# A change to a kernel

A Trainium2 kernel in raw Bass. Each change is traced through the code before it is run; then its result is given, and at the end why.

## The inputs

The reference program's inputs, by name, type and shape:

~~~text
L0_attn_hidden_states: float32 [8, 2048, 256]
L0_attn_in_proj_w: float32 [1024, 256]
L0_attn_conv1d_w: float32 [512, 4]
L0_attn_conv1d_b: float32 [512]
L0_attn_x_proj_w: float32 [48, 512]
L0_attn_dt_proj_w: float32 [512, 16]
L0_attn_dt_proj_b: float32 [512]
L0_attn_A_log: float32 [512, 16]
L0_attn_D_param: float32 [512]
L0_attn_out_proj_w: float32 [256, 512]
L0_ffn_gate_w: float32 [8, 256]
L0_ffn_ln_w: float32 [256]
L0_ffn_ln_b: float32 [256]
L0_ffn_fc1s: float32 [8, 1024, 256]
L0_ffn_b1s: float32 [8, 1024]
L0_ffn_fc2s: float32 [8, 256, 1024]
L0_ffn_b2s: float32 [8, 256]
~~~

## The kernel

This version passes the check below. Parts that the changes do not touch are left out, as marked.

~~~python
from contextlib import ExitStack
import concourse.bass as bass
from concourse import mybir
F32 = mybir.dt.float32
BF16 = mybir.dt.bfloat16
I32 = mybir.dt.int32
ALU = mybir.AluOpType
ACT = mybir.ActivationFunctionType
AX = mybir.AxisListType
P = 128
CH = 512
NB = CH // P
LN_EPS = 1e-5
class Alloc:
    def __init__(self, nc, ctx):
        self.nc, self.ctx = nc, ctx
    def sb(self, name, shape, dt=F32):
        return self.ctx.enter_context(self.nc.sbuf_tensor(name, shape, dt))
    def ps(self, name, shape, dt=F32):
        return self.ctx.enter_context(self.nc.psum_tensor(name, shape, dt))
    def sem(self, name):
        return self.ctx.enter_context(self.nc.semaphore(name))
# ... lines 23 to 99 left out
def stage1(nc, d, n_chunks, per_batch):
    DT, NS = 4, 16
# ... lines 102 to 105 left out
    with ExitStack() as ctx:
# ... lines 107 to 118 left out
        half = a.sb("half", [P, NB])
# ... lines 120 to 131 left out
        acc = [a.sb(f"acc{i}", [P, NB, 512]) for i in range(2)]
        pair = [a.sb(f"pair{i}", [P, NB, 512]) for i in range(2)]
        g = a.sb("g", [P, DT, CH])
        xres = d["xres"]
        stats = a.sb("stats", [P, NB, 6])
        mv = a.sb("mv", [P, NB, 2])
        ve = a.sb("ve", [P, NB])
        nmean = a.sb("nmean", [P, NB])
        rstd = a.sb("rstd", [P, NB])
        shift = a.sb("shift", [P, NB])
# ... lines 142 to 152 left out
        S = a.sem
        act_passed = S("act_passed")
        te_passed, dve_passed, sp_passed, pool_passed = S("te_passed"), S("dve_passed"), S("sp_passed"), S("pool_passed")
# ... lines 156 to 165 left out
        du_ok, gated, var_ok, rstd_ok = S("du_steps"), S("gated"), S("variance_ready"), S("rstd_ready")
        stats_ok, normed = S("stats_steps"), S("x1_ready")
        shift_ok = S("shift_ready")
# ... lines 169 to 208 left out
        with nc.Block() as block:
            @block.sync
            def _(sp):
# ... lines 212 to 251 left out
                def rows(t, c):
# ... lines 253 to 284 left out
            def _(pool):
# ... lines 286 to 310 left out
                def rstd_and_shift(c):
                    pool.wait_ge(stats_ok, 2 * (c - 1))
                    pool.sem_inc(pool_passed, 1)
                    pool.tensor_scalar(ve[:], mv[:, :, 1], LN_EPS, None, ALU.add).then_inc(var_ok, 1)
                    pool.tensor_scalar(nmean[:], mv[:, :, 0], -1.0, None, ALU.mult).then_inc(var_ok, 1)
                    pool.wait_ge(var_ok, 2 * (c - 1))
                    pool.tensor_tensor(rstd[:], ve[:], half[:], ALU.pow).then_inc(rstd_ok, 1)
                    pool.wait_ge(rstd_ok, c - 1)
                    pool.tensor_tensor(shift[:], nmean[:], rstd[:], ALU.mult).then_inc(shift_ok, 1)
# ... lines 320 to 330 left out
                    pool.tensor_tensor(d["scores"][:, bass.ds(r * NB, NB), :], lg[:],
                                       ssum[:].unsqueeze(2).to_broadcast([P, NB, 8]), ALU.mult).then_inc(sm, 1)
# ... lines 333 to 394 left out
            def _(act):
# ... lines 396 to 402 left out
                def decay(c, q, n, dt):
# ... lines 404 to 410 left out
                    act.activation(da[DA_SLOT[m]][:], dl[q][:, dt, :], ACT.Exp,
                                   scale=negA[:, dt, n:n + 1]).then_inc(exp_done, 1)
# ... lines 413 to 426 left out
                def evacuate(kind, i, c, q):
# ... lines 428 to 440 left out
                    elif kind == "C":
                        act.activation(dl[q][:, i, :], bank[:], ACT.Identity,
                                       bias=vecs[:, 0, i:i + 1]).then_inc(done, 1)
# ... lines 444 to 461 left out
                    elif kind == "D":
# ... lines 463 to 465 left out
                        act.activation(du[q][:, i, :], bank[:], ACT.Relu,
                                       bias=vecs[:, 1, i:i + 1]).then_inc(done, 1)
# ... lines 468 to 491 left out
                def other(what, i, c, q):
# ... lines 493 to 502 left out
                    elif what == "norm":
                        if i == 0:
                            act.wait_ge(shift_ok, c - 1)
                        done = act.activation(xres[:, i, :], xres[:, i, :], ACT.Identity,
                                              bias=shift[:, i:i + 1], scale=rstd[:, i:i + 1])
# ... lines 508 to 558 left out
                for b in range(2):
                    act.activation(xres[:, b, :], x_end[:, b, :], ACT.Identity, bias=shift[:, b:b + 1],
                                   scale=rstd[:, b:b + 1]).then_inc(norm_act, 1)
# ... lines 562 to 566 left out
            def _(te):
# ... lines 568 to 750 left out
            def _(dve):
# ... lines 752 to 776 left out
                def scan_tile(c, pos, n, dt):
                    unit = c * NS + n
# ... lines 779 to 917 left out
                    dve.tensor_tensor(d["scores"][:, (n_chunks - 2) * NB:n_chunks * NB, :], lg_end,
                                      ssum_end.unsqueeze(2).to_broadcast(each), ALU.mult).then_inc(sm_end, 1)
# ... lines 920 to 947 left out
def stage2(nc, d, n_tok):
    E, G = 8, 16
    SL = n_tok // (G * P)
    J = SL * P
    K = n_tok // E
    BITS, UPPER, TRY = 30, 14, 3
    HI = 1
    STEPS = BITS // 2
    with ExitStack() as ctx:
# ... lines 957 to 965 left out
        before = a.sb("groups_before", [P, P])
# ... lines 967 to 996 left out
        passed = a.sem("passed2")
# ... lines 998 to 1000 left out
        view = d["scores"].rearrange("p (g s) e -> p s e g", s=SL)
        with nc.Block() as block:
            @block.sync
            def _(sp):
                sp.dma_start(d["x1s"][:, 256:264].rearrange("(b p) e -> p b e", p=P), d["scores"]).then_inc(stored, 16)
                sp.wait_ge(stored, 16)
                sp.wait_ge(d["x1_out"], 16 * n_tok // CH)
                sp.wait_ge(d["x2_out"], 16 * n_tok // CH)
            @block.gpsimd
            def _(pool):
# ... lines 1011 to 1047 left out
            def _(act):
                halves = sc[:].bitcast(BF16).rearrange("p (j two) -> p j two", two=2)
                for h in range(2):
                    act.wait_ge(sc_ok, h + 1)
                    act.copy(sc_upper[:, h * 512:(h + 1) * 512], halves[:, h * 512:(h + 1) * 512, 1]).then_inc(upper_ok, 1)
            @block.tensor
            def _(te):
                for s in range(SL):
                    te.wait_ge(packed_ok, s // 4 + 1)
                    te.transpose(big[s // 4][:, (s % 4) * P:(s % 4 + 1) * P], packed[:, s, :], ident[:]
                                 ).then_inc(turned, 1)
                te.wait_ge(mats, 1)
                for i in range(STEPS):
                    for t in range(TRY):
                        te.wait_ge(compared, i * TRY + t + 1)
                        for s in range(SL):
                            last = te.matmul(cols[:, t, :], over[t][:, s * P:(s + 1) * P], own[:],
                                             start=s == 0, stop=s == SL - 1)
                    last.then_inc(col_ok, 1)
                    te.wait_ge(col_out, i + 1)
                    if i == 0:
                        te.wait_ge(spread_ok, 2)
                    for e in range(E):
                        last = te.matmul(reach[:], spread[:, e, :], col_cnt[:, :, e], start=e == 0, stop=e == E - 1)
                    last.then_inc(reached, 1)
                te.wait_ge(chain, 1)
                te.wait_ge(mats, 2)
                te.matmul(tot[:, 1:2], same[:], cnt[:], start=True, stop=True).then_inc(sums, 1)
                te.wait_ge(chain, 3)
                te.matmul(tot[:, 2:3], before[:], run[:, J - 1:J], start=True, stop=True).then_inc(sums, 1)
                te.wait_ge(chain, 7)
                te.matmul(tot[:, 3:4], before[:], pos[:, J - 1:J], start=True, stop=True).then_inc(sums, 1)
                te.wait_ge(chain, 9)
                for s in range(SL):
                    te.transpose(big[s // 4][:, (s % 4) * P:(s % 4 + 1) * P], run[:, s * P:(s + 1) * P], ident[:]
                                 ).then_inc(back, 1)
            @block.vector
            def _(dve):
                for h in range(2):
                    half = packed[:, 4 * h:4 * h + 4, :].rearrange("p s (e g) -> p s e g", e=E)
# ... lines 1088 to 1096 left out
                for i in range(STEPS):
                    now, nxt = best[i % 2], best[1 - i % 2]
                    scores = sc_upper if 2 * i + 2 <= UPPER else sc
# ... lines 1100 to 1125 left out
                dve.tensor_tensor_scan(run[:], ones[:], eq[:], 0.0, ALU.mult, ALU.add).then_inc(chain, 1)
                dve.wait_ge(sums, 2)
                dve.tensor_scalar(lim[:], tot[:, 1:2], -1.0, float(K), ALU.mult, ALU.add).then_inc(chain, 1)
# ... lines 1129 to 1131 left out
                dve.scalar_tensor_tensor(eq[:], run[:], lim[:], eq[:], ALU.is_le, ALU.mult).then_inc(chain, 1)
                dve.wait_ge(chain, 6)
                dve.tensor_tensor_scan(pos[:], eq[:], gt[:], 0.0, ALU.add, ALU.add).then_inc(chain, 1)
# ... lines 1135 to 1137 left out
                dve.sem_inc(passed, 1)
                dve.wait_ge(chosen_ok, 1)
                dve.scalar_tensor_tensor(run[:], pos[:], off[:], chosen[:], ALU.add, ALU.mult).then_inc(chain, 1)
# ... lines 1141 to 1148 left out
                for table, digit in ((d["lo"], part), (d["hi"], slot)):
                    dve.tensor_copy(table.rearrange("p e s g -> p s e g"),
                                    digit[:].rearrange("p (s e g) -> p s e g", s=SL, e=E)).then_inc(chain, 1)
                dve.wait_ge(chain, 14)
def stage3(nc, d, n_tok):
    E, G = 8, 16
    SL = n_tok // (G * P)
    K = n_tok // E
    NT = K // P
    NG = NT // 4
    FM = 8
    HR = 4
    OH = 4
    FR = mybir.dt.float32r
    assert NG == 4 and SL == 8
# ... lines 1164 to 1170 stand in the diff
        w2h = [a.sb(f"w2_upper{i}", [P, FM, 256], FR) for i in range(2)]
        w2l = [a.sb(f"w2_rest{i}", [P, FM, 256], FR) for i in range(2)]
        b1 = [a.sb(f"b1_{i}", [P, FM]) for i in range(2)]
        b2 = a.sb("b2", [P, E, 256])
# ... lines 1175 to 1181 stand in the diff
        xn = a.sb("xn", [P, 4, 256])
        stats = a.sb("stats3", [P, 4, 6])
        mv = a.sb("mv3", [P, 4, 2])
        ve = a.sb("ve3", [P, 4])
        nmean = a.sb("nmean3", [P, 4])
        rstd = a.sb("rstd3", [P, 4])
        shift = a.sb("shift3", [P, 4])
        yt, yth, ytl = a.sb("yt", [P, 2, 512]), a.sb("yt_upper", [P, 2, 512], FR), a.sb("yt_rest", [P, 2, 512], FR)
        hraw = a.sb("hraw", [P, HR, 512])
        hbh, hbl = a.sb("hidden_upper", [P, FM, 512], FR), a.sb("hidden_rest", [P, FM, 512], FR)
        ot = [a.sb(f"ot{i}", [P, 4, 256]) for i in range(2)]
        tp = [a.ps(f"tp{i}", [P, 512]) for i in range(2)]
        f1 = [a.ps(f"f1_{i}", [P, 512]) for i in range(2)]
        f2 = [a.ps(f"f2_{i}", [P, 512]) for i in range(2)]
# ... lines 1196 to 1201 stand in the diff
        gathered = [S(f"rows_gathered{t}") for t in range(NG)]
        added = [S(f"rows_added{t}") for t in range(NG)]
        st, var_ok, rstd_ok, xn_ok = S("stats3_steps"), S("variance3"), S("rstd3_ready"), S("xn_ready")
        shift_ok, first_issued = S("shift3_ready"), S("first_gathers_issued")
        first_var, xn_dve, yt_dve = S("first_variance"), S("first_xn_by_dve"), S("first_yt_by_dve")
        tp_ok, yt_ok = S("turned3"), S("yt_ready")
        f1_ok, gelu_ok, f2_ok = S("fc1_done"), S("gelu_done"), S("fc2_done")
        idxf_ok = S("idxf_ready")
# ... lines 1210 to 1215 stand in the diff
            return h_rest, grp * FM + m + 1
        def rest_of_hidden(eng, m, grp):
            eng.wait_ge(gelu_ok, grp * FM + m + 1)
            eng.tensor_tensor(hbl[:, m, :], hraw[:, m % HR, :], hbh[:, m, :].bitcast(F32),
                              ALU.subtract).then_inc(h_rest, 1)
        def flat(t):
            return t[:].rearrange("p k f -> p (k f)")
        with nc.Block() as block:
            def run(prologue, step):
                prologue()
                for e in range(E):
                    for t in range(NG):
                        step(e, t, e % 2, e < E - 1, e < E - 2, min(3, (E - e) * NG - 1 - t))
            @block.sync
            def _(sp):
                def load_weights(e, which):
                    if e > 0:
                        sp.wait_ge(w_rest, 2 * e + which)
                    src = d[("w1", "w2")[which]][bass.ds(e, 1)].rearrange("a p k f -> p (a k f)")
                    sp.dma_start(raw_weights(e, which), src).then_inc(w_in[which], 16)
                def load_bias(e, p):
                    sp.dma_start(b1[p][:], d["b1"][bass.ds(e, 1)].rearrange("a p k -> p (a k)")).then_inc(b1_in[p], 16)
                def prologue():
                    load_weights(0, 0)
                    load_weights(0, 1)
                    sp.dma_start(ln[:], d["ln"]).then_inc(small_in, 16)
# ... lines 1242 to 1249 stand in the diff
                        sp.wait_ge(f2_ok, e * NT + 4)
                        load_bias(e + 1, 1 - p)
                    if t == 1:
                        load_weights(e + 1, 1)
                run(prologue, step)
            @block.gpsimd
            def _(pool):
                pool.memset(half[:], -0.5).then_inc(made, 1)
                pool.wait_ge(made, 1)
                def gather(e, t, p):
                    grp = e * NG + t
                    if t == 0:
                        pool.wait_ge(idx_ok, e + 1)
                    if e > 0:
                        pool.wait_ge(ot_ok, grp - 3)
                    pool.sem_inc(pool_passed, 1)
                    for b in range(4):
                        pool.indirect_dma_start(
                            out=xg[t][:, b, :], out_offset=None, in_=d["x1s"],
                            in_offset=bass.IndirectOffsetOnAxis(ap=idx[p][:, 4 * t + b:4 * t + b + 1], axis=0),
                        ).then_inc(gathered[t], 16)
                def rstd_and_shift(grp):
                    pool.wait_ge(st, 2 * grp + 2)
                    pool.sem_inc(pool_passed, 1)
                    pool.wait_ge(shift_ok, grp)
                    pool.tensor_scalar(ve[:], mv[:, :, 1], LN_EPS, None, ALU.add).then_inc(var_ok, 1)
                    pool.tensor_scalar(nmean[:], mv[:, :, 0], -1.0, None, ALU.mult).then_inc(var_ok, 1)
# ... lines 1277 to 1283 stand in the diff
                    pool.wait_ge(ot_ok, e * NG + t + 1)
                    if t == 0 and e > 0:
                        for k in range(NG):
                            pool.wait_ge(added[k], 64 * e)
                    pool.sem_inc(pool_passed, 1)
                    for b in range(4):
                        pool.indirect_dma_start(
                            out=d["acc"], out_offset=bass.IndirectOffsetOnAxis(
                                ap=idx[p][:, 4 * t + b:4 * t + b + 1], axis=0),
                            in_=ot[t % 2][:, b, :], in_offset=None, compute_op=ALU.add).then_inc(added[t], 16)
                def prologue():
                    gather(0, 0, 0)
                    pool.memset(nmean[:], 0.0).then_inc(first_issued, 1)
# ... lines 1297 to 1306 stand in the diff
                    elif e > 0:
                        scatter(e - 1, NG - 1, 1 - p)
                    if ahead >= 2:
                        rstd_and_shift(grp + 2)
                    if ahead >= 3:
                        if t == 0:
                            gather(e, t + 3, p)
# ... lines 1314 to 1322 stand in the diff
                def normalise(grp, r):
                    act.wait_ge(shift_ok, grp + 1)
                    if grp > 0:
                        act.wait_ge(tp_ok, 2 * grp)
                    for b in range(4):
                        last = act.activation(xn[:, b, :], xg[r][:, b, 0:256], ACT.Identity,
                                              bias=shift[:, b:b + 1], scale=rstd[:, b:b + 1])
                    last.then_inc(xn_ok, 1)
                def turn_out(grp):
                    for k in range(2):
# ... lines 1333 to 1335 left out
                        for out in (yt, yth):
                            last = act.activation(out[:, k, :], tp[k][:], ACT.Identity, bias=ln[:, 1, k:k + 1],
                                                  scale=ln[:, 0, k:k + 1])
                        last.then_inc(yt_ok, 1)
                def step(e, t, p, following, later, ahead):
# ... lines 1341 to 1343 left out
                    for m in range(FM):
                        act.wait_ge(f1_ok, grp * FM + m + 1)
                        if m == 0 and grp > 0:
                            act.wait_ge(f2_ok, grp * 4)
                        if m == 0 and grp == 0:
                            act.wait_ge(w_rest, 2)
                        if m >= HR or grp > 0:
                            s, v = rest_done((m - HR) % FM, grp if m >= HR else grp - 1)
                            act.wait_ge(s, v)
                        for out in (hraw[:, m % HR, :], hbh[:, m, :]):
                            last = act.activation(out, f1[m % 2][:], ACT.Gelu_apprx_tanh, bias=b1[p][:, m:m + 1])
                        last.then_inc(gelu_ok, 1)
                        if m == 1 and grp == 0:
                            normalise(1, 1)
                    if ahead >= 1:
# ... lines 1359 to 1364 stand in the diff
                        act.copy(flat((w1h, w2h)[which][0]), raw_weights(0, which)).then_inc(w_upper, 1)
                    act.wait_ge(shift_ok, 1)
                    for b in range(2):
                        last = act.activation(xn[:, b, :], xg[0][:, b, 0:256], ACT.Identity,
                                              bias=shift[:, b:b + 1], scale=rstd[:, b:b + 1])
                    last.then_inc(xn_ok, 1)
                    act.wait_ge(small_in, 32)
                    for k in range(2):
# ... lines 1373 to 1376 left out
                        act.activation(yth[:, k, :], tp[k][:], ACT.Identity, bias=ln[:, 1, k:k + 1],
                                       scale=ln[:, 0, k:k + 1]).then_inc(yt_ok, 1)
                run(prologue, step)
            @block.tensor
            def _(te):
                def token_list(e, slabs):
                    for s in slabs:
                        te.wait_ge(oh_ok, e * SL + s + 1)
# ... lines 1385 to 1390 left out
                        last.then_inc(oh_used, 1)
                def turn(grp):
                    te.wait_ge(xn_ok, grp + 1)
# ... lines 1394 to 1406 left out
                def step(e, t, p, following, later, ahead):
# ... lines 1408 to 1429 left out
                    if t == 0:
                        te.wait_ge(w_rest, 2 * e + 2)
                        te.sem_inc(pe_passed, 1)
                    for b in range(4):
                        if grp > 0 and b % 2 == 0:
                            te.wait_ge(biased, 2 * (grp - 1) + b // 2 + 1)
                        rows = slice(b * P, (b + 1) * P)
                        out = f2[b // 2][:, (b % 2) * 256:(b % 2 + 1) * 256]
                        for m in range(FM):
                            if b == 0:
                                te.wait_ge(gelu_ok, grp * FM + m + 1)
# ... lines 1441 to 1448 left out
                        last.then_inc(f2_ok, 1)
                run(prologue, step)
            @block.vector
            def _(dve):
                def list_rhs(e):
                    hi = d["hi"][:, e].rearrange("p s (g two) -> p (s g) two", two=2)
                    wide = [P, SL * G // 2, 16, 2]
                    found = isin[:].rearrange("p s g t two -> p (s g) t two")
                    named = rhs[:].rearrange("p s g a t two -> p (s g) a t two")
                    if e > 0:
                        dve.wait_ge(oh_used, e * SL)
                        dve.wait_ge(rhs_ok, 3 * e)
                    dve.tensor_tensor(found, hi.unsqueeze(2).to_broadcast(wide),
                                      count_hi.unsqueeze(1).to_broadcast(wide), ALU.is_equal).then_inc(rhs_ok, 1)
                    dve.wait_ge(rhs_ok, 3 * e + 1)
                    numbers = blk.rearrange("p s (g two) -> p (s g) two", two=2)
                    dve.tensor_tensor(named[:, :, 0], found, numbers.unsqueeze(2).to_broadcast(wide),
                                      ALU.mult).then_inc(rhs_ok, 1)
                    dve.tensor_scalar(named[:, :, 1], found, pid[:, 0:1], None, ALU.mult).then_inc(rhs_ok, 1)
                def list_onehot(e, s):
# ... lines 1469 to 1475 stand in the diff
                    dve.wait_ge(oh_used, (e + 1) * SL)
                    dve.tensor_copy(idxf[:], lists[:, 16:32]).then_inc(idxf_ok, 1)
                    dve.wait_ge(idxf_ok, e + 1)
                    if e > 1:
                        for k in range(NG):
                            dve.wait_ge(added[k], 64 * (e - 1))
                    dve.scalar_tensor_tensor(idx[p][:], lists[:, 0:16], float(P), idxf[:], ALU.mult, ALU.add
                                             ).then_inc(idx_ok, 1)
                def row_stats(grp, e, r):
                    dve.wait_ge(gathered[r], 64 * (e + 1))
                    for b in range(4):
                        last = dve.bn_stats(stats[:, b, :], xg[r][:, b, 0:256])
                    last.then_inc(st, 1)
                def variance(grp):
                    if grp > 0:
                        dve.wait_ge(shift_ok, grp)
                    dve.wait_ge(st, 2 * grp + 1)
                    dve.sem_inc(dve_passed, 1)
                    for b in range(4):
                        last = dve.bn_aggr(mv[:, b, :], stats[:, b, :])
                    last.then_inc(st, 1)
                def split_weights(e, p, which):
# ... lines 1498 to 1503 left out
                    dve.tensor_tensor(flat((w1l, w2l)[which][p]), raw, upper.bitcast(F32), ALU.subtract
                                      ).then_inc(w_rest, 1)
                def rest_of_input(grp):
                    for k in range(2):
                        dve.wait_ge(yt_ok, 2 * grp + k + 1)
                        dve.tensor_tensor(ytl[:, k, :], yt[:, k, :], yth[:, k, :].bitcast(F32), ALU.subtract
                                          ).then_inc(yt_rest, 1)
                def prologue():
# ... lines 1512 to 1519 left out
                    dve.wait_ge(st, 2)
                    dve.tensor_scalar(ve[:], mv[:, :, 1], LN_EPS, None, ALU.add).then_inc(first_var, 1)
                    dve.wait_ge(rstd_ok, 1)
                    dve.scalar_tensor_tensor(shift[:], mv[:, :, 0], -1.0, rstd[:], ALU.mult, ALU.mult
                                             ).then_inc(shift_ok, 1)
                    dve.wait_ge(shift_ok, 1)
                    for b in range(2, 4):
                        last = dve.tensor_scalar(xn[:, b, :], xg[0][:, b, 0:256], rstd[:, b:b + 1], shift[:, b:b + 1],
                                                 ALU.mult, ALU.add)
# ... lines 1529 to 1531 left out
                    for k in (1, 0):
# ... lines 1533 to 1535 left out
                            dve.wait_ge(yt_ok, 1)
                        dve.tensor_scalar(yt[:, k, :], tp[k][:], ln[:, 0, k:k + 1], ln[:, 1, k:k + 1],
                                          ALU.mult, ALU.add).then_inc(yt_dve, 1)
                    dve.wait_ge(yt_dve, 2)
                    rest_of_input(0)
                    row_stats(1, 0, 1)
# ... lines 1542 to 1548 stand in the diff
                    rest_of_hidden(dve, 1, grp)
                    if grp == 0:
                        list_onehot(1, 1)
                    elif listing:
                        list_onehot(x, s)
                    rest_of_hidden(dve, 2, grp)
                    rest_of_hidden(dve, 3, grp)
                    if grp == 0:
                        list_onehot(1, 2)
                    rest_of_hidden(dve, 4, grp)
                    if grp == 0:
                        list_onehot(1, 3)
                    elif listing:
# ... lines 1562 to 1577 left out
                    if ahead >= 1:
                        rest_of_input(grp + 1)
                    if grp > 1:
                        dve.wait_ge(added[(t - 2) % NG], 64 * (e + (1 if t >= 2 else 0)))
                    for i in range(2):
                        dve.wait_ge(f2_ok, grp * 4 + 2 * i + 2)
                        if grp == 0:
                            dve.wait_ge(small_in, 32)
                        dve.tensor_tensor(ot[t % 2][:, 2 * i:2 * i + 2, :], f2[i][:].rearrange("p (b f) -> p b f", b=2),
                                          b2[:, bass.ds(e, 1), :].to_broadcast([P, 2, 256]), ALU.add).then_inc(biased, 1)
                    dve.wait_ge(biased, 2 * grp + 2)
                    for b in range(4):
                        s = xg[t][:, b, bass.ds(256 + e, 1)]
# ... lines 1591 to 1681 stand in the diff
        d["blk"] = a.sb("blk", [P, n_tok // (16 * P), 16], BF16)[:]
        d["pid"] = a.sb("pid", [P, 1])[:]
        d["x1_out"], d["x2_out"] = a.sem("x1_out"), a.sem("x2_out")
        stage1(nc, d, n_tok // CH, n_tok // n_batch // CH)
        d["lo"] = a.sb("lo", [P, n_tok // (16 * P), 8, 16], BF16)[:]
# ... lines 1687 to 1693 stand in the diff
    from concourse.bass_utils import run_bass_kernel_spmd
    c = np.ascontiguousarray
    at = {k[3:]: np.asarray(v) for k, v in inputs.items()}
    x = at["attn_hidden_states"]
    n_batch, seq, dm = x.shape
    n_tok = n_batch * seq
    xf = x.reshape(n_tok, dm)
# ... lines 1701 to 1718 left out
    d["acc"] = nc.dram_tensor("sums", [n_tok, dm], F32).ap()
# ... lines 1720 to 1723 left out
~~~

## The check

Each version is built for the chip and then run in the instruction-level simulator with its race detector on. The run must end, and the outputs must be finite and agree with the reference within bounds. A version can fail by a data race, a semaphore race, a deadlock, NaN or inf, wrong values, a read of memory that it has not written, or a refusal by the build. The simulator fills memory that was never written with NaN and refuses most reads of bytes that still belong to an earlier tile.

## Change 1, to the kernel above

~~~diff
--- before.py
+++ after.py
@@ -1164,7 +1164,7 @@
     with ExitStack() as ctx:
         a = Alloc(nc, ctx)
         ident, count, count_hi, blk, pid = d["ident"], d["count"], d["count_hi"], d["blk"], d["pid"]
-        half = a.sb("half3", [P, 4])
+        half = a.sb("half3", [P, 8])
         wraw = a.sb("wraw", [P, 2048])
         w1h = [a.sb(f"w1_upper{i}", [P, 2, 1024], FR) for i in range(2)]
         w1l = [a.sb(f"w1_rest{i}", [P, 2, 1024], FR) for i in range(2)]
@@ -1175,7 +1175,8 @@
         ln = a.sb("ln", [P, 2, 2])
         isin = a.sb("isin", [P, SL, G // 2, 16, 2], BF16)
         rhs = a.sb("rhs", [P, SL, G // 2, 2, 16, 2], BF16)
-        onehot = [a.sb(f"onehot{i}", [P, G // 2, P, 2], BF16) for i in range(OH)]
+        onehots = a.sb("onehots", [P, OH, G // 2, P, 2], BF16)
+        onehot = [onehots[:, i] for i in range(OH)]
         idxf = a.sb("idxf", [P, 16])
         idx = [a.sb(f"idx{i}", [P, NT], I32) for i in range(2)]
         xg = [a.sb(f"xg{i}", [P, 4, 264]) for i in range(4)]
@@ -1196,6 +1197,7 @@
         lists = a.ps("lists", [P, 32])
         S = a.sem
         pool_passed, dve_passed, pe_passed = S("pool_passed3"), S("dve_passed3"), S("pe_passed3")
+        sp_passed3 = S("sp_passed3")
         made = S("made3")
         small_in, w_in, b1_in = S("small_in"), [S(f"weights_in{i}") for i in range(2)], [S(f"bias_in{i}") for i in range(2)]
         rhs_ok, oh_ok, oh_used, idx_ok = S("rhs_steps"), S("onehot_ready"), S("onehot_used"), S("idx_ready")
@@ -1210,6 +1212,38 @@
         biased, ot_ok = S("biased"), S("out_rows_ready")
         w_upper, w_rest = S("weights_upper"), S("weights_rest")
         yt_rest, h_rest = S("yt_rest_ready"), S("hidden_rest_ready")
+        LAST = E - 1
+        R = 8
+        PAIRS = n_tok // (P * R)
+        UNITS = [("late", 0), ("rows", 0), ("rows", 1), ("rows", 2), ("late", 1), ("rows", 3), ("rows", 4), ("rows", 5),
+                 ("late", 2), ("rows", 6), ("rows", 7), ("rows", 8), ("late", 3)] + [("rows", k) for k in range(9, PAIRS)]
+        BY_POOL = (1, 3, 5, 7, 9, 11, 14)
+        BY_ACT = {1: (0, 2), 2: (4,), 3: tuple(k for k in range(5, PAIRS) if k not in BY_POOL)}
+        ACT_PAIRS = [k for t in (1, 2, 3) for k in BY_ACT[t]]
+        assert sorted(ACT_PAIRS + list(BY_POOL)) == list(range(PAIRS))
+        row_view = d["acc"].rearrange("(n p r) f -> n p (r f)", p=P, r=R)
+        out_view = d["out"].rearrange("(n p r) f -> n p (r f)", p=P, r=R)
+        row_bufs = [d["wide"], wraw[:], rhs[:].bitcast(F32).rearrange("p s g a t two -> p (s g a t two)")] + [
+            onehots[:, 2 * i:2 * i + 2].bitcast(F32).rearrange("p o g t two -> p (o g t two)") for i in range(2)]
+        NBUF = len(row_bufs)
+        late = [x[:, :, 0:256] for x in xg]
+        stats4 = a.sb("stats4", [P, 2, R, 6])
+        mv4 = a.sb("mv4", [P, len(UNITS), R, 2])
+        ve4, nmean4, rstd4, shift4 = [a.sb(x, [P, len(UNITS), R]) for x in ("ve4", "nmean4", "rstd4", "shift4")]
+        score = a.sb("score", [P, NG, 4])
+        rows_in, rows_out = [S(f"rows_in{i}") for i in range(NBUF)], [S(f"rows_out{i}") for i in range(NBUF)]
+        late_in, late_out = [S(f"late_in{t}") for t in range(NG)], S("late_out")
+        scored, merged, late_normed = S("score_halved"), S("late_summed"), S("late_normed")
+        st4, var4, rstd4_ok, shift4_ok = S("stats4_steps"), S("variance4"), S("rstd4_ready"), S("shift4_ready")
+        rows_act, rows_pool = S("rows_normed_act"), S("rows_normed_pool")
+        def unit(kind, i):
+            return UNITS.index((kind, i))
+        def row_tile(k):
+            return row_bufs[k % NBUF].rearrange("p (r f) -> p r f", r=R)
+        def rows_normed(k):
+            if k in BY_POOL:
+                return rows_pool, BY_POOL.index(k) + 1
+            return rows_act, ACT_PAIRS.index(k) + 1
         def raw_weights(e, which):
             return flat(hraw) if e == 0 and which == 1 else wraw[:]
         def rest_done(m, grp):
@@ -1242,8 +1276,29 @@
                     load_bias(0, 0)
                     sp.dma_start(b2[:].rearrange("p e f -> p (e f)"), d["b2"].partition_broadcast(P)
                                  ).then_inc(small_in, 16)
+                def final_rows():
+                    def load(k):
+                        sp.dma_start(row_bufs[k % NBUF], row_view[k]).then_inc(rows_in[k % NBUF], 16)
+                    for k in range(NG):
+                        sp.wait_ge(added[k], 64 * LAST)
+                    sp.sem_inc(sp_passed3, 1)
+                    sp.wait_ge(w_rest, 2 * E)
+                    sp.sem_inc(sp_passed3, 1)
+                    sp.wait_ge(oh_used, E * SL)
+                    for k in range(NBUF):
+                        load(k)
+                    for k in range(PAIRS):
+                        s, v = rows_normed(k)
+                        sp.wait_ge(s, v)
+                        sp.dma_start(out_view[k], row_bufs[k % NBUF]).then_inc(rows_out[k % NBUF], 16)
+                        j = k - 1
+                        if j >= 0 and j + NBUF < PAIRS:
+                            sp.wait_ge(rows_out[j % NBUF], 16 * (j // NBUF + 1))
+                            load(j + NBUF)
                 def step(e, t, p, following, later, ahead):
                     if not following:
+                        if t == 0:
+                            final_rows()
                         return
                     if t == 0:
                         load_weights(e + 1, 0)
@@ -1277,7 +1332,7 @@
                     if grp > 0:
                         pool.wait_ge(xn_ok, grp)
                     pool.wait_ge(var_ok, 2 * grp)
-                    pool.tensor_tensor(rstd[:], ve[:], half[:], ALU.pow).then_inc(rstd_ok, 1)
+                    pool.tensor_tensor(rstd[:], ve[:], half[:, 0:4], ALU.pow).then_inc(rstd_ok, 1)
                     pool.wait_ge(rstd_ok, grp + 1)
                     pool.tensor_tensor(shift[:], nmean[:], rstd[:], ALU.mult).then_inc(shift_ok, 1)
                 def scatter(e, t, p):
@@ -1297,10 +1352,57 @@
                     gather(0, 1, 0)
                     pool.wait_ge(first_var, 1)
                     pool.sem_inc(pool_passed, 1)
-                    pool.tensor_tensor(rstd[:], ve[:], half[:], ALU.pow).then_inc(rstd_ok, 1)
+                    pool.tensor_tensor(rstd[:], ve[:], half[:, 0:4], ALU.pow).then_inc(rstd_ok, 1)
                     gather(0, 2, 0)
                     rstd_and_shift(1)
+                def late_rows(some):
+                    for t in some:
+                        pool.wait_ge(xn_ok, LAST * NG + t + 1)
+                        pool.sem_inc(pool_passed, 1)
+                        for b in range(4):
+                            pool.indirect_dma_start(
+                                out=late[t][:, b, :], out_offset=None, in_=d["acc"],
+                                in_offset=bass.IndirectOffsetOnAxis(
+                                    ap=idx[LAST % 2][:, 4 * t + b:4 * t + b + 1], axis=0)).then_inc(late_in[t], 16)
+                def final_rstd(kind, i):
+                    x, n = unit(kind, i), R if kind == "rows" else 4
+                    pool.wait_ge(var4, x + 1)
+                    pool.tensor_tensor(rstd4[:, x, 0:n], ve4[:, x, 0:n], half[:, 0:n], ALU.pow).then_inc(rstd4_ok, 1)
+                    pool.wait_ge(rstd4_ok, x + 1)
+                    pool.tensor_tensor(shift4[:, x, 0:n], nmean4[:, x, 0:n], rstd4[:, x, 0:n], ALU.mult
+                                       ).then_inc(shift4_ok, 1)
+                def final_norm(k):
+                    x, tile = unit("rows", k), row_tile(k)
+                    pool.wait_ge(shift4_ok, x + 1)
+                    for r in range(R):
+                        last = pool.tensor_scalar(tile[:, r, :], tile[:, r, :], rstd4[:, x, r:r + 1],
+                                                  shift4[:, x, r:r + 1], ALU.mult, ALU.add)
+                    last.then_inc(rows_pool, 1)
+                def last_step(t):
+                    if t == 0:
+                        scatter(LAST - 1, NG - 1, 1 - LAST % 2)
+                        rstd_and_shift(LAST * NG + 2)
+                        gather(LAST, 3, LAST % 2)
+                        for k in range(NG):
+                            pool.wait_ge(added[k], 64 * LAST)
+                        late_rows((0, 1, 2))
+                        final_rstd("late", 0)
+                        final_rstd("rows", 0)
+                        rstd_and_shift(LAST * NG + 3)
+                    elif t == 1:
+                        for kind, i in UNITS[2:5]:
+                            final_rstd(kind, i)
+                            if kind == "rows" and i in BY_POOL:
+                                final_norm(i)
+                        late_rows((3,))
+                        for kind, i in UNITS[5:]:
+                            final_rstd(kind, i)
+                            if kind == "rows" and i in BY_POOL:
+                                final_norm(i)
                 def step(e, t, p, following, later, ahead):
+                    if e == LAST:
+                        last_step(t)
+                        return
                     grp = e * NG + t
                     if t > 0:
                         scatter(e, t - 1, p)
@@ -1314,9 +1416,17 @@
                         else:
                             gather(e + 1, t - 1, 1 - p)
                 run(prologue, step)
-                scatter(E - 1, NG - 1, 1)
-                for k in range(NG):
-                    pool.wait_ge(added[k], 64 * E)
+                for b in range(NBUF):
+                    pool.wait_ge(rows_out[b], 16 * ((PAIRS - 1 - b) // NBUF + 1))
+                pool.sem_inc(pool_passed, 1)
+                for t in range(NG):
+                    pool.wait_ge(late_normed, t + 1)
+                    for b in range(4):
+                        pool.indirect_dma_start(
+                            out=d["out"], out_offset=bass.IndirectOffsetOnAxis(
+                                ap=idx[LAST % 2][:, 4 * t + b:4 * t + b + 1], axis=0),
+                            in_=late[t][:, b, :], in_offset=None).then_inc(late_out, 16)
+                pool.wait_ge(late_out, 16 * 4 * NG)
             @block.scalar
             def _(act):
                 act.preload_act_table_set("gelu_apprx_tanh_and_others")
@@ -1359,6 +1469,16 @@
                         turn_out(grp + 1)
                     if ahead >= 2:
                         normalise(grp + 2, (t + 2) % NG)
+                    if e == LAST:
+                        for k in BY_ACT.get(t, ()):
+                            final_norm(k)
+                def final_norm(k):
+                    x, tile = unit("rows", k), row_tile(k)
+                    act.wait_ge(shift4_ok, x + 1)
+                    for r in range(R):
+                        last = act.activation(tile[:, r, :], tile[:, r, :], ACT.Identity, bias=shift4[:, x, r:r + 1],
+                                              scale=rstd4[:, x, r:r + 1])
+                    last.then_inc(rows_act, 1)
                 def prologue():
                     for which in range(2):
                         act.wait_ge(w_in[which], 16)
@@ -1469,7 +1589,7 @@
                     if e > 0 or s >= OH:
                         dve.wait_ge(oh_used, e * SL + s - OH + 1)
                     lo = d["lo"][:, e, s, :].rearrange("p (g two) -> p g two", two=2)
-                    dve.tensor_tensor(onehot[s % OH][:], lo.unsqueeze(2).to_broadcast([P, G // 2, P, 2]),
+                    dve.tensor_tensor(onehot[s % OH], lo.unsqueeze(2).to_broadcast([P, G // 2, P, 2]),
                                       count.unsqueeze(1).to_broadcast([P, G // 2, P, 2]),
                                       ALU.is_equal).then_inc(oh_ok, 1)
                 def list_index(e, p):
@@ -1542,7 +1662,76 @@
                     variance(1)
                     list_rhs(1)
                     list_onehot(1, 0)
+                def final_stats(kind, i, some):
+                    x = unit(kind, i)
+                    n = R if kind == "rows" else 4
+                    tile = row_tile(i) if kind == "rows" else late[i]
+                    if some[0] == 0:
+                        if kind == "rows":
+                            dve.wait_ge(rows_in[i % NBUF], 16 * (i // NBUF + 1))
+                        else:
+                            dve.wait_ge(merged, i + 1)
+                    for r in some:
+                        last = dve.bn_stats(stats4[:, x % 2, r, :], tile[:, r, :])
+                    if some[-1] < n - 1:
+                        return
+                    last.then_inc(st4, 1)
+                    dve.wait_ge(st4, 2 * x + 1)
+                    for r in range(n):
+                        last = dve.bn_aggr(mv4[:, x, r, :], stats4[:, x % 2, r, :])
+                    last.then_inc(st4, 1)
+                    dve.wait_ge(st4, 2 * x + 2)
+                    dve.tensor_scalar(nmean4[:, x, 0:n], mv4[:, x, 0:n, 0], -1.0, None, ALU.mult)
+                    dve.tensor_scalar(ve4[:, x, 0:n], mv4[:, x, 0:n, 1], LN_EPS / 4, None, ALU.add).then_inc(var4, 1)
+                def late_norm(t):
+                    x = unit("late", t)
+                    dve.wait_ge(shift4_ok, x + 1)
+                    for b in range(4):
+                        last = dve.tensor_scalar(late[t][:, b, :], late[t][:, b, :], rstd4[:, x, b:b + 1],
+                                                 shift4[:, x, b:b + 1], ALU.mult, ALU.add)
+                    last.then_inc(late_normed, 1)
+                def last_step(t):
+                    grp, e = LAST * NG + t, LAST
+                    inner = 3 * t - 2
+                    for m in range(FM):
+                        rest_of_hidden(dve, m, grp)
+                        if m == 5 and t < 2:
+                            row_stats(grp + 2, e, t + 2)
+                            variance(grp + 2)
+                        if m % 2 == 1 and t > 0:
+                            final_stats("rows", inner, range(m - 1, m + 1))
+                    if t < 3:
+                        rest_of_input(grp + 1)
+                    dve.tensor_scalar(score[:, t, :], xg[t][:, :, 256 + e], 0.5, None, ALU.mult).then_inc(scored, 1)
+                    if t > 0:
+                        final_stats("rows", inner + 1, range(R))
+                        late_norm(t - 1)
+                    if t < 2:
+                        dve.wait_ge(added[t + 2], 64 * e)
+                    for i in range(2):
+                        dve.wait_ge(f2_ok, grp * 4 + 2 * i + 2)
+                        dve.tensor_tensor(ot[t % 2][:, 2 * i:2 * i + 2, :], f2[i][:].rearrange("p (b f) -> p b f", b=2),
+                                          b2[:, bass.ds(e, 1), :].to_broadcast([P, 2, 256]), ALU.add).then_inc(biased, 1)
+                    dve.wait_ge(biased, 2 * grp + 2)
+                    dve.sem_inc(dve_passed, 1)
+                    dve.wait_ge(scored, t + 1)
+                    dve.sem_inc(dve_passed, 1)
+                    dve.wait_ge(late_in[t], 64)
+                    for b in range(4):
+                        last = dve.scalar_tensor_tensor(late[t][:, b, :], ot[t % 2][:, b, :], score[:, t, b:b + 1],
+                                                        late[t][:, b, :], ALU.mult, ALU.add)
+                    last.then_inc(merged, 1)
+                    final_stats("late", t, range(4))
+                    final_stats("rows", 3 * t, range(R))
+                    if t == 3:
+                        final_stats("rows", 10, range(R))
+                        late_norm(3)
+                        for k in range(11, PAIRS):
+                            final_stats("rows", k, range(R))
                 def step(e, t, p, following, later, ahead):
+                    if e == LAST:
+                        last_step(t)
+                        return
                     grp = e * NG + t
                     x, s, listing = (e + 1, 4 + 2 * t, following) if t < 2 else (e + 2, 2 * t - 4, later)
                     rest_of_hidden(dve, 0, grp)
@@ -1591,91 +1780,13 @@
                         last = dve.tensor_scalar(ot[t % 2][:, b, :], ot[t % 2][:, b, :], s, 0.5, ALU.mult, ALU.mult)
                     last.then_inc(ot_ok, 1)
                 run(prologue, step)
-def stage4(nc, d, n_tok):
-    R, NBUF = 4, 8
-    n = n_tok // (P * R)
-    with ExitStack() as ctx:
-        a = Alloc(nc, ctx)
-        half = a.sb("half4", [P, R])
-        x = [a.sb(f"rows{i}", [P, R, 256]) for i in range(NBUF)]
-        stats = a.sb("stats4", [P, R, 6])
-        mv = [a.sb(f"mv4_{i}", [P, R, 2]) for i in range(NBUF)]
-        ve = [a.sb(f"ve4_{i}", [P, R]) for i in range(NBUF)]
-        rstd = [a.sb(f"rstd4_{i}", [P, R]) for i in range(NBUF)]
-        shift = [a.sb(f"shift4_{i}", [P, R]) for i in range(NBUF)]
-        shift_ok = a.sem("shift4_ready")
-        passed = a.sem("passed4")
-        half_ok = a.sem("half4_ready")
-        x_in = [a.sem(f"rows_in{i}") for i in range(NBUF)]
-        x_out = [a.sem(f"rows_out{i}") for i in range(NBUF)]
-        st, var_ok, rstd_ok, normed = a.sem("stats4_steps"), a.sem("variance4"), a.sem("rstd4_ready"), a.sem("normed4")
-        view = d["acc"].rearrange("(n p r) f -> n p r f", p=P, r=R)
-        out = d["out"].rearrange("(n p r) f -> n p r f", p=P, r=R)
-        with nc.Block() as block:
-            @block.sync
-            def _(sp):
-                def load(i, b):
-                    sp.dma_start(x[b][:], view[bass.ds(i, 1)].rearrange("a p r f -> p (a r) f")).then_inc(x_in[b], 16)
-                for b in range(NBUF):
-                    load(b, b)
-                with sp.Fori(1, n // NBUF) as j:
-                    for b in range(NBUF):
-                        sp.wait_ge(x_out[b], 16 * j)
-                        load(NBUF * j + b, b)
-            @block.scalar
-            def _(act):
-                with act.Fori(0, n // NBUF) as j:
-                    for b in range(NBUF):
-                        i = NBUF * j + b
-                        act.wait_ge(shift_ok, i + 1)
-                        for r in range(R):
-                            last = act.activation(x[b][:, r, :], x[b][:, r, :], ACT.Identity,
-                                                  bias=shift[b][:, r:r + 1], scale=rstd[b][:, r:r + 1])
-                        last.then_inc(normed, 1)
-                        act.wait_ge(normed, i + 1)
-                        act.dma_start(out[bass.ds(i, 1)].rearrange("a p r f -> p (a r) f"), x[b][:]).then_inc(x_out[b], 16)
-                for b in range(NBUF):
-                    act.wait_ge(x_out[b], 16 * n // NBUF)
-            @block.gpsimd
-            def _(pool):
-                pool.memset(half[:], -0.5).then_inc(half_ok, 1)
-                pool.wait_ge(half_ok, 1)
-                with pool.Fori(0, n // NBUF) as j:
-                    for b in range(NBUF):
-                        pool.wait_ge(var_ok, NBUF * j + b + 1)
-                        pool.tensor_tensor(rstd[b][:], ve[b][:], half[:], ALU.pow).then_inc(rstd_ok, 1)
-            @block.vector
-            def _(dve):
-                def row_stats(i, j, b):
-                    dve.wait_ge(x_in[b], 16 * (j + 1))
-                    for r in range(R):
-                        last = dve.bn_stats(stats[:, r, :], x[b][:, r, :])
-                    last.then_inc(st, 1)
-                    dve.wait_ge(st, 2 * i + 1)
-                    dve.sem_inc(passed, 1)
-                    for r in range(R):
-                        last = dve.bn_aggr(mv[b][:, r, :], stats[:, r, :])
-                    last.then_inc(st, 1)
-                    dve.wait_ge(st, 2 * i + 2)
-                    dve.tensor_scalar(ve[b][:], mv[b][:, :, 1], LN_EPS / 4, None, ALU.add).then_inc(var_ok, 1)
-                def norm(i, b):
-                    dve.wait_ge(rstd_ok, i + 1)
-                    dve.scalar_tensor_tensor(shift[b][:], mv[b][:, :, 0], -1.0, rstd[b][:], ALU.mult, ALU.mult
-                                             ).then_inc(shift_ok, 1)
-                row_stats(0, 0, 0)
-                with dve.Fori(0, n // NBUF - 1) as j:
-                    for b in range(NBUF):
-                        row_stats(NBUF * j + b + 1, j + (b + 1) // NBUF, (b + 1) % NBUF)
-                        norm(NBUF * j + b, b)
-                for b in range(NBUF):
-                    if b + 1 < NBUF:
-                        row_stats(n - NBUF + b + 1, n // NBUF - 1, b + 1)
-                    norm(n - NBUF + b, b)
 def program(nc, d, n_tok, n_batch):
     with ExitStack() as ctx:
         a = Alloc(nc, ctx)
-        d["scores"] = a.sb("scores", [P, n_tok // P, 8])[:]
-        d["xres"] = a.sb("xres", [P, NB, 256])[:]
+        wide = a.sb("scores_and_rows", [P, 2, n_tok // 16])
+        d["scores"] = wide[:, 0].rearrange("p (b e) -> p b e", e=8)
+        d["xres"] = wide[:, 1].rearrange("p (b f) -> p b f", b=NB)
+        d["wide"] = wide[:].rearrange("p k f -> p (k f)")
         d["ident"] = a.sb("ident", [P, P])[:]
         d["count"] = a.sb("count", [P, P, 2], BF16)[:]
         d["count_hi"] = a.sb("count_hi", [P, 16, 2], BF16)[:]
@@ -1687,7 +1798,6 @@
         d["hi"] = a.sb("hi", [P, n_tok // (16 * P), 8, 16], BF16)[:]
         stage2(nc, d, n_tok)
         stage3(nc, d, n_tok)
-        stage4(nc, d, n_tok)
 def kernel(**inputs):
     import numpy as np
     import concourse.bacc as bacc
~~~

### Trace

1. The hunks, in order.
 - `half` grows to [P, 8].
 - The four `onehot` tensors become slices of one `onehots`.
 - `sp_passed3` is added.
 - `UNITS`, the row buffers, `late` views of `xg`, statistics tensors and new semaphores are added.
 - SP gains `final_rows`.
 - Pool slices `half[:, 0:4]`, gains `late_rows`, `final_rstd`, `final_norm` and `last_step`, and replaces the last expert's scatter-add by a plain scatter into `out`.
 - ACT gains `final_norm`. DVE gains `final_stats`, `late_norm` and `last_step`.
 - `stage4` goes, and `scores` and `xres` become halves of `wide`.

2. Shapes. `SL == 8` gives n_tok = 16384, so `PAIRS` = 16. One row tile is 8*256 = 2048 fp32. `wide` is 2*1024, `wraw` is 2048, `rhs` is 8*8*2*16*2 = 4096 bf16 = 2048 fp32, and two one-hots are 2*2048 bf16 = 2048 fp32. All five buffers match. In `wide`, 128*8 = 1024 for scores and 4*256 = 1024 for `xres`.

3. Space in stage 3, bytes per partition.
 - Outer: `wide` 8192, `ident` 512, `count` 512, `count_hi` 64, `blk` 256, `pid` 4, `lo` and `hi` 4096: 13636.
 - Stage 3: `half` 32, `wraw` 8192, the eight weight tensors 65536, `b1` 64, `b2` 8192, `ln` 16, `isin` 4096, `rhs` 8192, `onehots` 16384, `idxf` and `idx` 192, `xg` 16896, `xn` 4096, small statistics 192, `yt` trio 12288, `hraw` 8192, hidden pair 32768, `ot` 8192: 193520.
 - New: `stats4` 384, `mv4` 1280, four of 640, `score` 64: 4288.
 - Total 211444. The Trainium skill's SBUF page gives 224 KiB less 16 KiB of scratch, about 208 KiB = 212992. About 1.5 KiB remain; rounding tiny tensors up to 32 bytes costs about a hundred. It fits, narrowly.

4. Are the reused buffers free when SP loads them? `wide`: the stage 2 SP block waits `stored` and `x1_out`, and stage 3 is a later block. `wraw`: `sp.wait_ge(w_rest, 2 * E)` is 16, met by the last split of expert 7's weights. The split's source copy precedes its subtraction. `rhs` and the one-hots: `sp.wait_ge(oh_used, E * SL)` = 64, the PE's last list matmuls. All close.

5. Unit order. `UNITS` indexes late0=0, rows0..2=1..3, late1=4, rows3..5=5..7, late2=8, rows6..8=9..11, late3=12, rows9..15=13..19. DVE runs t=0: late0, rows0; t=1: inner=1 in the m loop, rows2, late1, rows3; t=2: rows4, rows5, late2, rows6; t=3: rows7, rows8, late3, rows9, rows10, then 11..15. This is the same order, so `st4` at 2x+1 and 2x+2 and `var4` at x+1 name the right unit. Pool takes x=0,1, then 2..4, then 5..19. `stats4[x % 2]` is rewritten only after the `2 * x + 2` wait of unit x-2.

6. Does `nmean4`, written without an increment, reach Pool? The next DVE instruction writes `ve4` and increments `var4`. The Trainium skill's PSUM page describes VectorE's queue as strict FIFO, and that increment comes from a later instruction of the same queue. Closed.

7. Row semaphores. Buffer k%5 receives loads k and k+5. Load j+5 follows `sp.wait_ge(rows_out[j % NBUF], 16 * (j // NBUF + 1))`, and out j follows its normalisation, which follows the DVE wait on `rows_in`. Thus one DMA per semaphore is in flight. The last trip, k=11, j=10, loads 15. Pool's final thresholds are 64 for buffer 0 (0,5,10,15) and 48 for the others, which are exact totals. `late_in[t]` totals 64 and `late_out` 256, so those waits need every DMA.

8. Who normalises? ACT takes 0,2 | 4 | 6,8,10,12,13,15 and Pool takes 1,3,5,7,9,11,14; all 16 once. Both wait `shift4_ok` x+1, which carries DMA → DVE statistics → Pool order, so no in-place write precedes a statistics read.

9. Is `xg[t]` free for the late gather? `pool.wait_ge(xn_ok, LAST * NG + t + 1)` is 29, 30, 31, then 32: `normalise(28+t)` has read it, itself after the row statistics. The score columns 256+e lie outside 0:256, so the unordered DVE read `xg[t][:, :, 256 + e]` shares no byte with the gather. A detector that compared only bounding ranges would object, but by bytes there is no overlap.

10. Does the pipeline hang at t=0? Pool: `scatter(6,3)` needs `ot_ok` 28, the total of experts 0 to 6. `rstd_and_shift(30)` needs `st` 62 from DVE at m=5, which needs `gathered[2]` 512 from `gather(7,2)` issued at (6,3). `gather(7,3)` needs `ot_ok` 28. Then `added` 448 on all four, then late gathers 0 and 1, then 2 once ACT finishes `normalise(30)`. None needs a later Pool instruction. DVE waits `added[2]`, `f2_ok`, `late_in[0]`, then gives `var4` 1 and, with rows 0 loaded, 2. Pool moves to `rstd_and_shift(31)`, fed by DVE step 1 at m=5.

11. Middle trips. ACT at the end of step 1 does `normalise(31)`, rows 0, rows 2. Rows 2 needs Pool x=3, after DVE's rows 2; DVE gets there from step 1's gelu and `turn_out(30)`, both before ACT's wait. Load 5 needs normalisations 0 and 1; DVE asks for rows 5 after the m loop of step 2, which ACT reaches after both its tiles. Rows 7 in step 3's loop needs normalisation 3, on Pool after DVE ended step 1. Rows 8 needs 4, ACT's end of step 2.

12. Last trips. Rows 9 needs normalisation 5 (Pool), rows 10 needs 6 (ACT after its step 3), rows 11 needs 7, and so on to rows 15 needing 11. Each owner needs only earlier units. `late_norm(3)` needs `shift4_ok` 13, reached before rows 9. No cycle.

13. `ot` reuse: t=0 waits `added[2]` 448 and t=1 `added[3]` 448, the two scatters of expert 6 from those tiles. At t=2 and 3 DVE itself read the tile and waited `merged` before rewriting. `idx[1]` still holds expert 7's list; `scatter(LAST - 1, ...)` uses `idx[0]`.

14. Values. After experts 0..6, `acc` lacks expert 7. Late rows become acc + ot*score*0.5, matching the old `s, 0.5` multiply and add. LN uses `LN_EPS / 4` as before. SP writes all rows, then Pool waits every `rows_out` and overwrites the chosen rows. The final scatters of one expert name distinct tokens, so `out` has no conflicting bytes among them.

15. Operands. Pool touches only SBUF, scalars are fp32 [P, 1] slices, `half[:, 0:n]` covers n = 8 after the memset, and the bitcast views start on 4-byte boundaries. The `token_list` matmuls over `onehot` are left out; each entry is now an AP, which still accepts slicing.

16. No fault was found. The riskiest access is the late gather into live `xg` tiles, closed by `pool.wait_ge(xn_ok, LAST * NG + t + 1)`. The remaining doubts are the narrow space and the detector's treatment of the strided score read. The forecast is a pass.

Verdict before the run: it passes the check (chance of passing: 79 in 100).

### Result

The version passed the check. It also gave the right result on a Trainium2 chip.

## Why change 1 passed

A near version was refused by the build:

~~~text
AssertionError: ran out of SBUF while allocating tensor ot1 (dt.float32[128, 4, 256]); need 4096B, have 1472B (base=227872, top=229344)
  line 1830, in kernel: program(nc, d, n_tok, n_batch)
  line 1799, in program: stage3(nc, d, n_tok)
  line 1194, in stage3: ot = [a.sb(f"ot{i}", [P, 4, 256]) for i in range(2)]
  line 18, in sb: return self.ctx.enter_context(self.nc.sbuf_tensor(name, shape, dt))
~~~

From that version to this one:

~~~diff
--- before.py
+++ after.py
@@ -1178,5 +1178,4 @@
         onehots = a.sb("onehots", [P, OH, G // 2, P, 2], BF16)
         onehot = [onehots[:, i] for i in range(OH)]
-        spare_rows = a.sb("spare_rows", [P, 2048])
         idxf = a.sb("idxf", [P, 16])
         idx = [a.sb(f"idx{i}", [P, NT], I32) for i in range(2)]
@@ -1225,5 +1224,5 @@
         row_view = d["acc"].rearrange("(n p r) f -> n p (r f)", p=P, r=R)
         out_view = d["out"].rearrange("(n p r) f -> n p (r f)", p=P, r=R)
-        row_bufs = [spare_rows[:], wraw[:], rhs[:].bitcast(F32).rearrange("p s g a t two -> p (s g a t two)")] + [
+        row_bufs = [d["wide"], wraw[:], rhs[:].bitcast(F32).rearrange("p s g a t two -> p (s g a t two)")] + [
             onehots[:, 2 * i:2 * i + 2].bitcast(F32).rearrange("p o g t two -> p (o g t two)") for i in range(2)]
         NBUF = len(row_bufs)
@@ -1785,6 +1784,8 @@
     with ExitStack() as ctx:
         a = Alloc(nc, ctx)
-        d["scores"] = a.sb("scores", [P, n_tok // P, 8])[:]
-        d["xres"] = a.sb("xres", [P, NB, 256])[:]
+        wide = a.sb("scores_and_rows", [P, 2, n_tok // 16])
+        d["scores"] = wide[:, 0].rearrange("p (b e) -> p b e", e=8)
+        d["xres"] = wide[:, 1].rearrange("p (b f) -> p b f", b=NB)
+        d["wide"] = wide[:].rearrange("p k f -> p (k f)")
         d["ident"] = a.sb("ident", [P, P])[:]
         d["count"] = a.sb("count", [P, P, 2], BF16)[:]
~~~

The easiest thing to break was SBUF space, because the pass over the rows now lives inside stage 3 beside all its weights and hidden tiles. The near version allocated `spare_rows`, [P, 2048] fp32, 8192 bytes per partition, as its first row buffer. The build refused it at `ot1`: 4096 bytes needed, 1472 left below top 229344.

This version drops `spare_rows`. It makes `scores` and `xres` the two 1024-word halves of one tensor, `wide = a.sb("scores_and_rows", [P, 2, n_tok // 16])`, and puts `d["wide"]` first in `row_bufs`. That costs no new bytes. From the message, the end of `ot1` becomes 227872 + 4096 - 8192 = 223776. The later `stats4`, `mv4`, four statistics tensors and `score` add 4288, giving 228064 and leaving 1280 bytes before any padding of those tensors.

The reuse also needs the old contents to be dead. Stage 2 waits `stored` after copying the scores out. Stage 3's SP loads the row buffers only after every `sp.wait_ge(added[k], 64 * LAST)`, so the gathers and scatters of experts 0 to 6, which are built from stage 2's result, have already finished. No printed line of stage 3 reads `scores` or `xres`. The limit is from the message, the sizes from the code.

The trace in hindsight. The forecast was right. Step 3 decided it, with step 4 closing the reuse of `wide`. The sum of 211444 recounts. Adding 8192 for `spare_rows` and removing the 4288 and the 4096 of `ot1` gives 211252, which is 16620 below the message's base: the 16 KiB reserve plus 236 bytes. With top 32 bytes under 224 KiB, the 1548 bytes left in step 3 shrink to 1280, so "It fits, narrowly" holds.

The run settles the space doubt and, for the simulator's detector, the strided score read of step 9. The chip result was also right. Step 15 left the `token_list` matmuls open because their lines are left out; the build accepted them. Step 16 ranked the late gather as riskiest, while the near version broke on space.

To carry over. When a later stage is folded into one that nearly fills SBUF, add up the bytes per partition, and for each buffer borrowed instead of allocated find the wait that shows its old contents are dead.
